# A change to a kernel

A Trainium2 kernel in Tile for eight cores. Each change is traced through the code before it is run; then its result is given, and at the end why.

## The inputs

From the reference program:

~~~python
kernel_name = 'mk_macaron_d1_jaxref_r8_17dc33'
~~~

The reference program's inputs, by name, type and shape, before any split over the cores:

~~~text
L0_attn_x: bfloat16 [8, 512, 128]
L0_attn_W_attn: bfloat16 [384, 128]
L0_attn_W_proj: bfloat16 [128, 128]
L0_attn_lora_attn_A: bfloat16 [128, 64]
L0_attn_lora_attn_B: bfloat16 [64, 384]
L0_attn_lora_proj_A: bfloat16 [128, 64]
L0_attn_lora_proj_B: bfloat16 [64, 128]
L0_attn_bn_gamma: bfloat16 [384]
L0_attn_bn_beta: bfloat16 [384]
L0_ffn_gate_w: bfloat16 [32, 128]
L0_ffn_gate_up_w: bfloat16 [32, 128, 128]
L0_ffn_down_w: bfloat16 [32, 128, 64]
~~~

## The kernel

This version passes the check below. Parts that the changes do not touch are left out, as marked.

~~~python
import concourse.bass as bass
import concourse.tile as tile
from concourse import mybir
from concourse.libnrt import PhysicalAddress, get_dma_mask_from_physical, logical_to_physical_core_id
from concourse.masks import make_identity
F32 = mybir.dt.float32
BF16 = mybir.dt.bfloat16
ALU = mybir.AluOpType
ACT = mybir.ActivationFunctionType
AX = mybir.AxisListType
PSUM = bass.MemoryType.PSUM
EPS = 1e-5
NEG = -1.0e30
P = 128
def input_shard_spec():
    eight = ("core_a", "core_b", "hbm")
    return {"L0_attn_x": (eight, None, None),
            "L0_ffn_gate_up_w": (None, eight, None),
            "L0_ffn_down_w": (None, None, eight)}
def kernel(tc, ins, outs):
    nc = tc.nc
    x_in = ins["L0_attn_x"]
    out = outs[0]
    groups = [list(range(8))]
    from contextlib import ExitStack
    from types import SimpleNamespace
    with ExitStack() as st:
        cst = st.enter_context(tc.sbuf_pool(name="cst", bufs=1))
        wk = st.enter_context(tc.sbuf_pool(name="wk", bufs=1))
        rot = st.enter_context(tc.sbuf_pool(name="rot", bufs=16))
        pg = st.enter_context(tc.tile_pool(name="pg", bufs=2, space=PSUM))
        pu = st.enter_context(tc.tile_pool(name="pu", bufs=2, space=PSUM))
        py = st.enter_context(tc.tile_pool(name="py", bufs=2, space=PSUM))
        pm = st.enter_context(tc.tile_pool(name="pm", bufs=2, space=PSUM))
        x_sb = cst.tile([P, 2, 2, 128], BF16, name="x_sb")
        nc.sync.dma_start(out=x_sb[:].rearrange("p h i c -> p h (i c)"),
                          in_=x_in[0].rearrange("(h p i) c -> p h (i c)", h=2, i=2))
        wgu = cst.tile([P, 2, 2, 128], BF16, name="wgu")
# ... lines 39 to 42 left out
        gate_sb = cst.tile([32, 128], BF16, name="gate_sb")
        nc.sync.dma_start(out=gate_sb[:], in_=ins["L0_ffn_gate_w"][:, :])
        dwn = cst.tile([P, 32, 8], BF16, name="dwn")
        with nc.allow_non_contiguous_dma("short rows"):
            nc.sync.dma_start(out=dwn[:], in_=ins["L0_ffn_down_w"].rearrange("e h d -> h e d"))
        wat = cst.tile([P, 3, 128], BF16, name="wat")
        la = cst.tile([P, 64], BF16, name="la")
        lb = cst.tile([64, 384], BF16, name="lb")
        wpr = cst.tile([P, 128], BF16, name="wpr")
        pa = cst.tile([P, 64], BF16, name="pa")
        pb = cst.tile([64, 128], BF16, name="pb")
        gam = cst.tile([P, 3], BF16, name="gam")
        bet = cst.tile([P, 3], BF16, name="bet")
        def load_attn():
            nc.sync.dma_start(out=wat[:], in_=ins["L0_attn_W_attn"].rearrange("(i j) c -> i j c", j=3))
            nc.sync.dma_start(out=la[:], in_=ins["L0_attn_lora_attn_A"][:, :])
            nc.sync.dma_start(out=lb[:], in_=ins["L0_attn_lora_attn_B"][:, :])
            nc.sync.dma_start(out=wpr[:], in_=ins["L0_attn_W_proj"][:, :])
            nc.sync.dma_start(out=pa[:], in_=ins["L0_attn_lora_proj_A"][:, :])
            nc.sync.dma_start(out=pb[:], in_=ins["L0_attn_lora_proj_B"][:, :])
            with nc.allow_non_contiguous_dma("gamma/beta"):
                nc.sync.dma_start(out=gam[:], in_=ins["L0_attn_bn_gamma"].rearrange("(g p) -> p g", p=P))
                nc.sync.dma_start(out=bet[:], in_=ins["L0_attn_bn_beta"].rearrange("(g p) -> p g", p=P))
        nc.scalar.preload_act_table_set("natural_log_exp_and_others")
        ident = cst.tile([P, 128], BF16, name="ident")
        make_identity(nc, ident[:])
        cmat = cst.tile([P, 128], BF16, name="cmat")
        nc.gpsimd.tensor_scalar_add(cmat[:], ident[:], -1.0 / 128)
        epsb = cst.tile([P, 1], F32, name="epsb")
        nc.gpsimd.memset(epsb[:], EPS)
        mhalf = cst.tile([P, 4], F32, name="mhalf")
        nc.gpsimd.memset(mhalf[:], -0.5)
        msk = cst.tile([P, 2, 2, 128], BF16, name="msk")
        def mask_part(n):
            if n == 0:
                nc.gpsimd.memset(msk[:], 0.0)
                return
            i, k = (n - 1) // 2, (n - 1) % 2
            nc.gpsimd.affine_select(out=msk[:, i, k, :], in_=msk[:, i, k, :], pattern=[[-1, 128]],
                                    compare_op=ALU.is_ge, fill=NEG, base=(0 if k <= i else -1),
                                    channel_multiplier=1)
        wT = [cst.tile([P, 8, 2, 128], BF16, name=f"wT{t}") for t in range(2)]
        dT = cst.tile([P, 8, 2, 128], BF16, name="dT")
        myw = [cst.tile([P, 2, 128], BF16, name=f"myw{t}") for t in range(2)]
        myd = cst.tile([P, 2, 128], BF16, name="myd")
        def prep_w(t, copy):
            ps = (pg, pu)[t].tile([P, 2, 128], BF16, tag="gu"[t], name=f"wt{t}")
            for b in range(2):
                nc.tensor.transpose(ps[:, b, :], wgu[:, t, b, :], ident[:])
            copy(myw[t][:], ps[:])
        pd = pg.tile([P, 2, 128], BF16, tag="g")
        def prep_d_pe():
            dwv = dwn[:].rearrange("h e (k b) -> h b (e k)", k=4)
            for b in range(2):
                nc.tensor.transpose(pd[:, b, :], dwv[:, b, :], ident[:])
        def share(cc, sem, dst, src):
            return cc.remote_dma_broadcast_einops(
                dst[:].rearrange("p r b h -> p r (b h)"), src[:].rearrange("p b h -> p (b h)"),
                remote_sem=sem, repeat="R p f -> S p R f")
        def ln_stats(src, n, nm):
            st6 = wk.tile([P, n, 6], F32, name="st6" + nm)
            mv = wk.tile([P, n, 2], F32, name="mv" + nm)
            for i in range(n):
                nc.vector.bn_stats(out=st6[:, i, :], in_=src[i])
            for i in range(n):
                nc.vector.bn_aggr(out=mv[:, i, :], in_=st6[:, i, :])
            return mv
        def ln_rstd(mv, n, nm, on_act):
            rs = wk.tile([P, n], F32, name="rs" + nm)
            nmr = wk.tile([P, n], F32, name="nmr" + nm)
            if on_act:
                lv = wk.tile([P, n], F32, name="lv" + nm)
                nc.scalar.activation(lv[:], mv[:, :, 1], ACT.Ln, bias=epsb[:])
                nc.scalar.activation(rs[:], lv[:], ACT.Exp, scale=-0.5)
            else:
                ve = wk.tile([P, n], F32, name="ve" + nm)
                nc.vector.tensor_scalar_add(ve[:], mv[:, :, 1], EPS)
                nc.gpsimd.tensor_tensor(rs[:], ve[:], mhalf[:, :n], op=ALU.pow)
            return rs, nmr
        def ln_nmr(mv, rs, nmr):
            nc.vector.scalar_tensor_tensor(nmr[:], mv[:, :, 0], -1.0, rs[:], op0=ALU.mult, op1=ALU.mult)
        def ln_apply(src, mv, rs, nmr, o, zT, nm, engs=("dve", "act")):
            z = wk.tile([P, 2, 128], BF16, name="z" + nm)
            def norm():
                for i in range(2):
                    k = o + i
                    if engs[i] == "act":
                        nc.scalar.activation(z[:, i, :], src[k], ACT.Identity, bias=nmr[:, k:k + 1],
                                             scale=rs[:, k:k + 1])
                    else:
                        eng = nc.vector if engs[i] == "dve" else nc.gpsimd
                        eng.tensor_scalar(z[:, i, :], src[k], mv[:, k, 0:1], rs[:, k:k + 1],
                                          op0=ALU.subtract, op1=ALU.mult)
            pz = []
            def turn():
                pz.append(pm.tile([P, 2, 128], BF16, tag="m", name="pz" + nm))
                for i in range(2):
                    nc.tensor.transpose(pz[0][:, i, :], z[:, i, :], ident[:])
            def keep(copy):
                copy(zT, pz[0][:].rearrange("p i t -> p (i t)"))
            def flip(copy=nc.vector.tensor_copy):
                turn()
                keep(copy)
            flip.turn, flip.keep = turn, keep
            return norm, flip
        gateT = cst.tile([P, 32], BF16, name="gateT")
        gateC = cst.tile([P, 2, 32], BF16, name="gateC")
        def router(n, nm, zTs, gT, use_exp, rs=None):
            r = {}
            def logits():
                r["pl"] = pl = pm.tile([P, n, 32], F32, tag="m", name="pl" + nm)
                for i in range(n):
                    for k, g in enumerate(gT):
                        nc.tensor.matmul(pl[:, i, :], zTs[i // 2][:, (i % 2) * 128:(i % 2 + 1) * 128], g,
                                         start=(k == 0), stop=(k == len(gT) - 1))
            def maxes():
                pl = r["pl"]
                r["m8"] = m8 = wk.tile([P, n, 8], F32, name="m8" + nm)
                r["rep"] = wk.tile([P, n, 32], F32, name="rep" + nm)
                r["lg"] = lg = wk.tile([P, n, 32], F32, name="lg" + nm)
                r["wbs"] = [None] * (n // 2)
                for i in range(n):
                    nc.vector.max(out=m8[:, i, :], in_=pl[:, i, :])
            def shift():
                pl, m8, lg = r["pl"], r["m8"], r["lg"]
                if rs is not None:
                    for i in range(n):
                        nc.vector.tensor_scalar(lg[:, i, :], pl[:, i, :], m8[:, i, 0:1], rs[:, i:i + 1],
                                                op0=ALU.subtract, op1=ALU.mult)
                else:
                    nc.vector.tensor_tensor(lg[:], pl[:], m8[:, :, 0:1].to_broadcast([P, n, 32]), op=ALU.subtract)
            def top8():
                maxes()
                shift()
            def match():
                for i in range(n):
                    nc.vector.match_replace(out=r["rep"][:, i, :], in_to_replace=r["m8"][:, i, :],
                                            in_values=r["pl"][:, i, :], imm_value=NEG)
            def act():
                r["ex"] = ex = wk.tile([P, n, 32], F32, name="ex" + nm)
                if use_exp:
                    r["ins"] = nc.scalar.activation(ex[:], r["lg"][:], ACT.Exp)
                else:
                    r["th"] = th = wk.tile([P, n, 32], F32, name="th" + nm)
                    r["ins"] = nc.scalar.activation(th[:], r["lg"][:], ACT.Tanh, scale=0.5)
            def denom(eng=nc.gpsimd):
                r["dn"] = dn = wk.tile([P, n, 32], F32, name="dn" + nm)
                eng.tensor_scalar(dn[:], r["th"][:], -1.0, 1.0, op0=ALU.mult, op1=ALU.add)
            def quot():
                nc.vector.reciprocal(r["dn"][:], r["dn"][:])
            def numer():
                nc.vector.scalar_tensor_tensor(r["ex"][:], r["th"][:], 1.0, r["dn"][:], op0=ALU.add, op1=ALU.mult)
            def mask():
                ex = r["ex"]
                nc.vector.scalar_tensor_tensor(ex[:], r["rep"][:], 0.1 * NEG, ex[:], op0=ALU.is_lt, op1=ALU.mult)
            def total():
                r["sm"] = sm = wk.tile([P, n], F32, name="sm" + nm)
                nc.vector.tensor_reduce(out=sm[:], in_=r["ex"][:], axis=AX.X, op=ALU.add)
            def inverse():
                nc.vector.reciprocal(r["sm"][:], r["sm"][:])
            def expand(hh):
                r["cbx", hh] = cbx = wk.tile([P, 2, 32, 4], BF16, name=f"cbx{nm}{hh}")
                for i in range(2):
                    nc.vector.tensor_scalar(cbx[:, i], r["ex"][:, 2 * hh + i].unsqueeze(2).to_broadcast([P, 32, 4]),
                                            r["sm"][:, 2 * hh + i:2 * hh + i + 1], None, op0=ALU.mult)
            def turn(hh):
                r["pw", hh] = pw = pm.tile([P, 2, 128], BF16, tag="m", name=f"pw{nm}{hh}")
                for i in range(2):
                    nc.tensor.transpose(pw[:, i, :], r["cbx", hh][:, i].rearrange("p e k -> p (e k)"), ident[:])
            def keep(hh, copy=nc.vector.tensor_copy):
                r["wbs"][hh] = wbc = wk.tile([P, 256], BF16, name=f"wbc{nm}{hh}")
                copy(wbc[:], r["pw", hh][:].rearrange("p i t -> p (i t)"))
            def spread(hh):
                turn(hh)
                keep(hh)
            return SimpleNamespace(**{k: v for k, v in locals().items() if callable(v)}, r=r)
        def ffn_front(jj, zT, act_u):
            g = pg.tile([P, 2, 256], F32, tag="g")
            u = pu.tile([P, 2, 256], F32, tag="u")
# ... lines 222 to 225 left out
            s = rot.tile([P, 2, 256], BF16, tag="s")
            nc.scalar.activation(s[:], g[:], ACT.Silu)
            if act_u:
                ub = rot.tile([P, 2, 256], BF16, tag="ub")
# ... lines 230 to 232 left out
        def ffn_t(s, u):
            t = rot.tile([P, 2, 256], BF16, tag="t")
            nc.vector.tensor_tensor(t[:], s[:], u[:], op=ALU.mult)
            return t
        def ffn_h(t, wbc, pool_h):
            h = rot.tile([P, 2, 256], BF16, tag="h")
            eng = nc.gpsimd if pool_h else nc.vector
            eng.tensor_tensor(h[:], t[:], wbc[:].unsqueeze(1).to_broadcast([P, 2, 256]), op=ALU.mult)
            return h
        def ffn_y(jj, h, y, first, last):
            for b in range(2):
                for i in range(2):
                    nc.tensor.matmul(y[:, i, :], h[:, b, i * 128:(i + 1) * 128], dT[:, jj, b, :],
                                     start=(first and jj == 0 and b == 0 and i == 0),
                                     stop=last, skip_group_check=True)
        ORDERED = {mybir.EngineType.PE, mybir.EngineType.DVE, mybir.EngineType.Activation}
        ALL4 = ORDERED | {mybir.EngineType.Pool}
        def ffn_stream(zTs, wbs, y, started, hooks, pool_h, act_u, lag, h_from=(0, 0), mid={}, late={}):
            fs, ts, hs = [], [], {}
            for n in range(-1, 20):
# ... lines 253 to 273 left out
        def ffn_list(seq, zTs, wbs, y, started, ops, pool_h, act_u):
            g, u, sv, tv, hv = {}, {}, {}, {}, {}
            names = seq.split()
            down = [[k for k in names if k[0] == "Y" and int(k[1:]) // 8 == h] for h in range(2)]
            for k in names:
                if k in ops:
                    ops[k]()
                    continue
                kind, n = k[0], int(k[1:])
                jj, h = n % 8, n // 8
                if kind in "GU":
                    ps = (pg if kind == "G" else pu).tile([P, 2, 256], F32, tag=kind.lower(), name=f"{kind}{n}")
                    for b in range(2):
                        nc.tensor.matmul(ps[:, b, :], wT[jj % 2][:, 4 * (kind == "U") + jj // 2, b, :], zTs[h],
                                         start=True, stop=True)
                    (g if kind == "G" else u)[n] = ps
                elif kind == "S":
                    sv[n] = rot.tile([P, 2, 256], BF16, tag="s", name="s")
                    nc.scalar.activation(sv[n][:], g[n][:], ACT.Silu)
                elif kind == "B":
                    ub = rot.tile([P, 2, 256], BF16, tag="ub")
                    nc.scalar.copy(ub[:], u[n][:])
                    u[n] = ub
                elif kind == "T":
                    tv[n] = ffn_t(sv[n], u[n])
                elif kind == "H":
                    hv[n] = ffn_h(tv[n], wbs()[h], n in pool_h)
                else:
                    first, last = k == down[h][0] and not started, k == down[h][-1]
                    for b in range(2):
                        for i in range(2):
                            nc.tensor.matmul(y[h][:, i, :], hv[n][:, b, i * 128:(i + 1) * 128], dT[:, jj, b, :],
                                             start=(first and b == 0 and i == 0), stop=last, skip_group_check=True)
        x_t = [x_sb[:, 0, 0, :], x_sb[:, 0, 1, :], x_sb[:, 1, 0, :], x_sb[:, 1, 1, :]]
        xT = wk.tile([P, 512], BF16, name="xT")
        zTa = [wk.tile([P, 256], BF16, name=f"zTa{h}") for h in range(2)]
        ys = [py.tile([P, 2, 128], F32, tag="y", name=f"y1{h}") for h in range(2)]
        warm = pg.tile([P, 128], F32, tag="g", name="warm")
        def busy(n, w=None, cols=128):
            for _ in range(n):
                if w is None:
                    nc.tensor.matmul(warm[:], ident[:], ident[:], start=True, stop=True)
                else:
                    nc.tensor.matmul(w[:, :cols], ident[:], xT[:, :cols], start=True, stop=True)
        order = tc.manual_schedule(engines=ALL4)
        order.__enter__()
        st6 = wk.tile([P, 4, 6], F32, name="st6a")
        mv = wk.tile([P, 4, 2], F32, name="mva")
        busy(3)
        px = pm.tile([P, 4, 128], BF16, tag="m")
# ... lines 324 to 330 left out
        ps = pm.tile([P, 32], BF16, tag="m")
# ... lines 332 to 334 left out
        pc = pu.tile([P, 32], F32, tag="u")
# ... lines 336 to 340 left out
        rs, nmr = ln_rstd(mv, 4, "a", True)
# ... lines 342 to 352 left out
        nc.vector.tensor_scalar_mul(myd[:], pd[:], 0.5)
        r1.match()
        with tc.collective(replica_groups=groups, shared_outs=[wT[0][:], wT[1][:], dT[:]], sems=3) as cc:
            sems = cc.sems
            incs = [share(cc, sems[t], wT[t], myw[t]) for t in range(2)]
            an1()
            incs.append(share(cc, sems[2], dT, myd))
            trigger = cc.last_trigger
            cc.wait_inc(sems[0], incs[0], acquire=[wT[0][:]])
            cc.wait_inc(sems[1], incs[1], acquire=[wT[1][:]])
            cc.wait_inc(sems[2], incs[2], acquire=[dT[:]])
        with tc.issue_after(trigger.ins):
            load_attn()
        r1.act()
        ld0 = nc.scalar.preload_act_table_set("silu_and_others")
        for h in range(2):
            nc.tensor.matmul(ys[h][:].rearrange("p i c -> p (i c)"), ident[:],
                             x_sb[:, h].rearrange("p i c -> p (i c)"),
                             start=True, stop=False, skip_group_check=True)
        busy(5)
        wmT = cst.tile([P, 128, 3], BF16, name="wmT")
        wcT = cst.tile([P, 128], BF16, name="wcT")
        wmTf = wmT[:].rearrange("p i j -> p (i j)")
        lpT = cst.tile([64, 2, 128], BF16, name="lpT")
        wmpT = cst.tile([P, 128], BF16, name="wmpT")
        pw_ = {}
        def prep_a0():
            pw_["a0"] = ps = pm.tile([64, 2, 128], BF16, tag="m", name="wa0")
            nc.tensor.transpose(ps[:, 0, :], la[:], ident[:])
            nc.tensor.transpose(ps[:, 1, :], pa[:], ident[:])
        def prep_a1():
            pw_["a1"] = ps = pm.tile([P, 3, 128], F32, tag="m", name="wa1")
            for j in range(3):
                nc.tensor.matmul(ps[:, j, :], wat[:, j, :], ident[:], start=True, stop=False)
                nc.tensor.matmul(ps[:, j, :], lb[:, j * 128:(j + 1) * 128], lpT[:, 0, :], start=False, stop=True)
        def prep_p1():
            ps = pm.tile([P, 128], F32, tag="m")
            nc.tensor.matmul(ps[:], wpr[:], ident[:], start=True, stop=False)
            nc.tensor.matmul(ps[:], pb[:], lpT[:, 1, :], start=False, stop=True)
            nc.scalar.copy(wmpT[:], ps[:])
        def prep_p2():
            ps = pm.tile([P, 128], F32, tag="m")
            nc.tensor.matmul(ps[:], wpr[:], wmpT[:], start=True, stop=True)
            nc.scalar.copy(wcT[:], ps[:])
        gqk = cst.tile([P, 2], F32, name="gqk")
        gbv = cst.tile([P, 2], F32, name="gbv")
        vp = [wk.tile([P, 2, 130], BF16, name=f"vp{h}") for h in range(2)]
        def prep_bn():
            nc.gpsimd.tensor_tensor(gqk[:, 0:1], gam[:, 0:1], gam[:, 1:2], op=ALU.mult)
            nc.gpsimd.tensor_tensor(gqk[:, 1:2], bet[:, 0:1], gam[:, 1:2], op=ALU.mult)
            nc.gpsimd.tensor_scalar_mul(gqk[:], gqk[:], float(128 ** -0.5))
            nc.gpsimd.tensor_copy(gbv[:, 0:1], gam[:, 2:3])
            nc.gpsimd.tensor_copy(gbv[:, 1:2], bet[:, 2:3])
            for h in range(2):
                nc.gpsimd.memset(vp[h][:, :, 128:129], 1.0)
        xq = wk.tile([P, 512], F32, name="xq")
        xkv = wk.tile([P, 2, 512], BF16, name="xkv")
        bst = wk.tile([P, 3, 2, 6], F32, name="bst")
        zTb = [wk.tile([P, 256], BF16, name=f"zTb{h}") for h in range(2)]
        ps_ = {}
        def project(h, c):
            pool, tag = ((pm, "m"), ((pg, "g"), (pg, "g"), (pu, "u"))[c])[h]
            ps_[h, c] = ps = pool.tile([P, 256], F32, tag=tag, name=f"qkv{h}{c}")
            nc.tensor.matmul(ps[:], wmTf[:, c * 128:(c + 1) * 128], zTb[h][:], start=True, stop=True)
        def evacuate(h, c):
            dst = xq[:, h * 256:(h + 1) * 256] if c == 0 else xkv[:, c - 1, h * 256:(h + 1) * 256]
            nc.scalar.copy(dst, ps_[h, c][:])
        def count(h, c):
            nc.vector.bn_stats(out=bst[:, c, h, :], in_=ps_[h, c][:])
        st2, mv2, ve2, rs2, nm2, zb = ([wk.tile([P] + d, t, name=f"{q}{h}") for h in range(2)] for q, d, t in (
            ("st2", [2, 6], F32), ("mv2", [2, 2], F32), ("ve2", [2], F32), ("rs2", [2], F32), ("nm2", [2], F32),
            ("zb", [2, 128], BF16)))
        def stats2(h):
            for i in range(2):
                nc.vector.bn_stats(out=st2[h][:, i, :], in_=ys[h][:, i, :])
        def aggr2(h):
            for i in range(2):
                nc.vector.bn_aggr(out=mv2[h][:, i, :], in_=st2[h][:, i, :])
        def var2(h):
            nc.vector.tensor_scalar_add(ve2[h][:], mv2[h][:, :, 1], EPS)
        def rstd2(h, on_pool):
            if on_pool:
                nc.gpsimd.tensor_tensor(rs2[h][:], ve2[h][:], mhalf[:, :2], op=ALU.pow)
            else:
                nc.scalar.activation(ve2[h][:], mv2[h][:, :, 1], ACT.Ln, bias=epsb[:])
                nc.scalar.activation(rs2[h][:], ve2[h][:], ACT.Exp, scale=-0.5)
        def shift2(h):
            ln_nmr(mv2[h], rs2[h], nm2[h])
        def norm2(h, i, on_act):
            if on_act:
                nc.scalar.activation(zb[h][:, i, :], ys[h][:, i, :], ACT.Identity, bias=nm2[h][:, i:i + 1],
                                     scale=rs2[h][:, i:i + 1])
            else:
                nc.vector.tensor_scalar(zb[h][:, i, :], ys[h][:, i, :], mv2[h][:, i, 0:1], rs2[h][:, i:i + 1],
                                        op0=ALU.subtract, op1=ALU.mult)
        def turn2(h):
            ps_[h, "z"] = ps = pm.tile([P, 2, 128], BF16, tag="m", name=f"pzb{h}")
            for i in range(2):
                nc.tensor.transpose(ps[:, i, :], zb[h][:, i, :], ident[:])
        def keep2(h, copy):
            copy(zTb[h][:], ps_[h, "z"][:].rearrange("p i t -> p (i t)"))
        w1 = []
        def filler():
            if not w1:
                w1.append(pu.tile([P, 512], F32, tag="u", name="w1"))
            busy(1, w1[0], 512)
        SEQ1 = (
            "mask tot f1 U2 G2 c1 U4 msk0 inv S2 x0 G4 msk1 pw0 S4 wbc0 a0 G9 S9 x1 G5 S5 T2 U9 T4 pw1 G6 S6 "
            "wbc1 H2 U5 G15 H4 T9 U6 T5 S15 G1 S1 Y2 U15 T6 G3 U1 H6 a0c T15 S3 G14 Y4 S14 U3 T1 T3 G13 U14 "
            "G8 T14 S13 S8 H9 H15 Y6 U10 G10 U8 H5 B10 H14 H3 Y9 G0 U0 S10 S0 Y3 B0 T8 T10 U13 H1 msk2 T13 "
            "G11 H10 S11 H13 Y5 U11 T0 Y1 H8 G7 B11 U7 H0 S7 G12 Y8 S12 U12 B12 T11 Y0 Y14 T7 H11 H7 T12 Y10 "
            "H12 bnp Y15 Y7 st0 Y13 Y11 load ag0 Y12 rs0 st1 ag1 a1 bz bz nz01 rs1 nz00 nm1 a1c nz11 fz0 bz "
            "nz10 fz1 cz0 msk3 pq0 cz1 pq1 nq0 nq1 pk1 pv1 nv1 eq0 eq1 ev1 nk1 pk0 ek1 nk0 pv0 ek0 nv0 msk4 "
            "ev0 ")
        stages = dict(
            f1=af1.turn, c1=lambda: af1.keep(nc.vector.tensor_copy), mask=r1.mask, tot=r1.total, inv=r1.inverse,
            x0=lambda: r1.expand(0), x1=lambda: r1.expand(1), pw0=lambda: r1.turn(0), pw1=lambda: r1.turn(1),
            wbc0=lambda: r1.keep(0, nc.scalar.copy), wbc1=lambda: r1.keep(1, nc.scalar.copy),
            bnp=prep_bn, bz=filler, a0=prep_a0, a0c=lambda: nc.scalar.copy(lpT[:], pw_["a0"][:]), a1=prep_a1,
            a1c=lambda: nc.scalar.copy(wmT[:].rearrange("p i j -> p j i"), pw_["a1"][:]),
            load=lambda: nc.scalar.preload_act_table_set("natural_log_exp_and_others"))
        for n in range(5):
            stages[f"msk{n}"] = lambda n=n: mask_part(n)
        for h in range(2):
            stages.update({f"st{h}": lambda h=h: stats2(h), f"ag{h}": lambda h=h: aggr2(h),
                           f"ve{h}": lambda h=h: var2(h), f"rs{h}": lambda h=h: rstd2(h, (0, 0)[h]),
                           f"nm{h}": lambda h=h: shift2(h), f"fz{h}": lambda h=h: turn2(h),
                           f"cz{h}": lambda h=h: keep2(h, (nc.scalar.copy, nc.vector.tensor_copy)[h])})
            for i in range(2):
                stages[f"nz{h}{i}"] = lambda h=h, i=i: norm2(h, i, ((0, 0), (1, 0))[h][i])
            for c, k in enumerate("qkv"):
                stages.update({f"p{k}{h}": lambda h=h, c=c: project(h, c), f"n{k}{h}": lambda h=h, c=c: count(h, c),
                               f"e{k}{h}": lambda h=h, c=c: evacuate(h, c)})
        ffn_list(SEQ1, [zTa[0][:], zTa[1][:]], lambda: r1.r["wbs"], ys, True, stages, (2, 4, 6, 9, 10, 11, 13, 14, 15), (0, 10, 11, 12))
        w2 = pu.tile([P, 512], F32, tag="u", name="w2")
        busy(2, w2, 512)
        prep_p1()
        busy(1, w2, 512)
        prep_p2()
        busy(7, w2, 512)
        every = wk.tile([P, 8, 3, 12], F32, name="every")
        with tc.collective(replica_groups=groups, shared_outs=[every[:]], sems=1) as cc:
            (recv,) = cc.sems
            inc = cc.remote_dma_broadcast_einops(
                every[:].rearrange("p r c s -> p r (c s)"), bst[:].rearrange("p c h s -> p (c h s)"),
                remote_sem=recv, repeat="R p f -> S p R f")
            cc.wait_inc(recv, inc, acquire=[every[:]])
        x1 = [wk.tile([P, 2, 128], F32, name=f"x1{h}") for h in range(2)]
        for h in range(2):
            nc.scalar.copy(x1[h][:], ys[h][:])
        gs = wk.tile([P, 3, 2], F32, name="gs")
        for c in range(2):
            nc.vector.bn_aggr(out=gs[:, c, :], in_=every[:, :, c, :])
        mneg = wk.tile([P, 1], F32, name="mneg")
        nc.vector.tensor_scalar_mul(mneg[:], gs[:, 0, 0:1], -1.0)
        nc.vector.bn_aggr(out=gs[:, 2, :], in_=every[:, :, 2, :])
        var = wk.tile([P, 3], F32, name="var")
        rstd = wk.tile([P, 3], F32, name="rstd")
        for sl in (slice(0, 2), slice(2, 3)):
            nc.scalar.activation(var[:, sl], gs[:, sl, 1], ACT.Ln, bias=epsb[:])
            nc.scalar.activation(rstd[:, sl], var[:, sl], ACT.Exp, scale=-0.5)
        qa = wk.tile([P, 1], F32, name="qa")
        nc.vector.scalar_tensor_tensor(qa[:], rstd[:, 0:1], rstd[:, 1:2], gqk[:, 0:1], op0=ALU.mult, op1=ALU.mult)
        qt = wk.tile([P, 1], F32, name="qt")
        nc.vector.tensor_tensor(qt[:], rstd[:, 1:2], gqk[:, 1:2], op=ALU.mult)
        qb = wk.tile([P, 1], F32, name="qb")
        nc.vector.scalar_tensor_tensor(qb[:], mneg[:], qa[:], qt[:], op0=ALU.mult, op1=ALU.add)
        qe = [wk.tile([P, 256], BF16, name=f"qe{h}") for h in range(2)]
        nc.vector.tensor_scalar(qe[0][:], xq[:, 0:256], qa[:], qb[:], op0=ALU.mult, op1=ALU.add)
        nc.scalar.activation(qe[1][:], xq[:, 256:512], ACT.Identity, bias=qb[:], scale=qa[:])
        av = wk.tile([P, 1], F32, name="av")
        nc.gpsimd.tensor_tensor(av[:], rstd[:, 2:3], gbv[:, 0:1], op=ALU.mult)
        wca = wk.tile([P, 128], BF16, name="wca")
        nc.gpsimd.tensor_scalar(wca[:], wcT[:], av[:], None, op0=ALU.mult)
        bv = wk.tile([P, 1], F32, name="bv")
        nc.gpsimd.tensor_scalar(bv[:], gs[:, 2, 0:1], av[:], gbv[:, 1:2], op0=ALU.mult, op1=ALU.subtract)
        bvb = wk.tile([P, 128], BF16, name="bvb")
        nc.gpsimd.tensor_scalar(bvb[:], bv[:].to_broadcast([P, 128]), -1.0, None, op0=ALU.mult)
        x2 = [wk.tile([P, 2, 128], F32, name=f"x2{h}") for h in range(2)]
        at = [{} for _ in range(4)]
        spool = ((pg, "g"), (pg, "g"), (pu, "u"), (pu, "u"))
        def a_scores(k):
            h, i = k // 2, k % 2
            n = 256 * (h + 1)
            pool, tag = spool[k]
            at[k]["ss"] = ss = pool.tile([P, 512], F32, tag=tag, name=f"ss{k}")
            nc.tensor.matmul(ss[:, :n], qe[h][:, i * 128:(i + 1) * 128], xkv[:, 0, :n], start=True, stop=False)
            nc.tensor.matmul(ss[:, n - 256:n], ident[:], msk[:, i].rearrange("p k t -> p (k t)"),
                             start=False, stop=True)
        def a_max(k):
            n = 256 * (k // 2 + 1)
            at[k]["nm"] = nm = wk.tile([P, 1], F32, name=f"nm{k}")
            nc.vector.tensor_reduce(out=nm[:], in_=at[k]["ss"][:, :n], axis=AX.X, op=ALU.max, negate=True)
        def a_exp(k):
            n = 256 * (k // 2 + 1)
            at[k]["p"] = p = wk.tile([P, 512], BF16, name=f"p{k}")
            nc.scalar.activation(p[:, :n], at[k]["ss"][:, :n], ACT.Exp, bias=at[k]["nm"][:])
        def a_flip(k):
            n = 256 * (k // 2 + 1)
            pool, tag = spool[k]
            at[k]["pp"] = pp = pool.tile([P, 512], BF16, tag=tag, name=f"pp{k}")
            for b in range(n // 128):
                nc.tensor.transpose(pp[:, b * 128:(b + 1) * 128], at[k]["p"][:, b * 128:(b + 1) * 128], ident[:])
        def a_copy(k, copy):
            n = 256 * (k // 2 + 1)
            at[k]["pT"] = pT = wk.tile([P, 512], BF16, name=f"pT{k}")
            copy(pT[:, :n], at[k]["pp"][:, :n])
        def a_out(k):
            n = 256 * (k // 2 + 1)
            at[k]["po"] = po = pm.tile([P, 130], F32, tag="m", name=f"po{k}")
            for b in range(n // 128):
                nc.tensor.matmul(po[:, :129], at[k]["pT"][:, b * 128:(b + 1) * 128], vp[b // 2][:, b % 2, :129],
                                 start=(b == 0), stop=(b == n // 128 - 1))
        def a_recip(k):
            at[k]["ri"] = ri = wk.tile([P, 1], F32, name=f"ri{k}")
            nc.vector.reciprocal(ri[:], at[k]["po"][:, 128:129])
        def a_norm(k):
            if "ri" not in at[k]:
                a_recip(k)
            po, ri = at[k]["po"], at[k]["ri"]
            nc.vector.scalar_tensor_tensor(x2[k // 2][:, k % 2, :], po[:, 0:128], ri[:], x1[k // 2][:, k % 2, :],
                                           op0=ALU.mult, op1=ALU.add)
        vcopy = nc.vector.tensor_copy
        zTc = [wk.tile([P, 256], BF16, name=f"zTc{h}") for h in range(2)]
        src2 = [[x2[h][:, i, :] for i in range(2)] for h in range(2)]
        w3 = py.tile([P, 512], F32, tag="y", name="w3")
        a_scores(0)
        a_scores(1)
        a_max(0)
        a_max(1)
        a_scores(2)
        pv = pm.tile([P, 4, 128], F32, tag="m")
        for i in range(4):
            nc.tensor.matmul(pv[:, i, :], xkv[:, 1, i * 128:(i + 1) * 128], wca[:], start=True, stop=False)
            nc.tensor.matmul(pv[:, i, :], bvb[:], wcT[:], start=False, stop=True)
        a_exp(0)
        a_max(2)
        a_exp(1)
        a_flip(0)
        a_copy(0, vcopy)
        nc.scalar.copy(vp[0][:, :, 0:128], pv[:, 0:2, :])
        a_flip(1)
        a_scores(3)
        a_copy(1, vcopy)
        nc.scalar.copy(vp[1][:, :, 0:128], pv[:, 2:4, :])
        a_exp(2)
        a_out(0)
        a_out(1)
        a_recip(0)
        a_recip(1)
        a_norm(0)
        a_norm(1)
        a_flip(2)
        x2b = wk.tile([P, 2, 128], BF16, name="x2b")
        nc.scalar.copy(x2b[:], x2[0][:])
        a_copy(2, nc.scalar.copy)
        px2 = pm.tile([P, 2, 128], BF16, tag="m")
        busy(2, w3, 512)
        for i in range(2):
            nc.tensor.transpose(px2[:, i, :], x2b[:, i, :], ident[:])
        x2T = wk.tile([P, 256], BF16, name="x2T")
        mvc = ln_stats(src2[0], 2, "c0")
        vcopy(x2T[:], px2[:].rearrange("p i t -> p (i t)"))
        rsc = wk.tile([P, 2], F32, name="rsc0")
        lvc = wk.tile([P, 2], F32, name="lvc0")
        nc.scalar.activation(lvc[:], mvc[:, :, 1], ACT.Ln, bias=epsb[:])
        nc.scalar.activation(rsc[:], lvc[:], ACT.Exp, scale=-0.5)
        a_max(3)
        a_exp(3)
        c0 = router(2, "c0", [x2T[:]], [gateC[:, 0, :], gateC[:, 1, :]], True, rsc)
        c0.logits()
        busy(6, w3, 512)
        nf, ff = ln_apply(src2[0], mvc, rsc, None, 0, zTc[0][:], "c0", ("dve", "dve"))
        c0.top8()
        rb = {}
        def ln3b_aggr():
            rb["mv"] = mv3 = wk.tile([P, 2, 2], F32, name="mvc1")
            for i in range(2):
                nc.vector.bn_aggr(out=mv3[:, i, :], in_=rb["st"][:, i, :])
        def ln3b_stats():
            rb["st"] = wk.tile([P, 2, 6], F32, name="st6c1")
            for i in range(2):
                nc.vector.bn_stats(out=rb["st"][:, i, :], in_=src2[1][i])
        def ln3b_var():
            rb["ve"] = wk.tile([P, 2], F32, name="vec1")
            nc.vector.tensor_scalar_add(rb["ve"][:], rb["mv"][:, :, 1], EPS)
        def ln3b_pow():
            rb["rs"] = wk.tile([P, 2], F32, name="rsc1")
            nc.gpsimd.tensor_tensor(rb["rs"][:], rb["ve"][:], mhalf[:, :2], op=ALU.pow)
        def ln3b_norm():
            n, rb["flip"] = ln_apply(src2[1], rb["mv"], rb["rs"], None, 0, zTc[1][:], "c1", ("dve", "dve"))
            n()
        wb2 = [None, None]
        res = [wk.tile([P, 256], BF16, name=f"res{h}") for h in range(2)]
        allr = [wk.tile([P, 8, 256], BF16, name=f"allr{h}") for h in range(2)]
        c1 = router(2, "c1", [zTc[1][:]], [gateT[:]], False)
        nc.gpsimd.memset(allr[1][:], 0.0)
        y2 = [py.tile([P, 2, 128], F32, tag="y", name=f"y2{h}") for h in range(2)]
        def result(h):
            nc.vector.tensor_tensor(res[h][:], x2[h][:].rearrange("p i c -> p (i c)"),
                                    y2[h][:].rearrange("p i c -> p (i c)"), op=ALU.add)
        def send(h):
            return cc.remote_dma_broadcast_einops(allr[h][:], res[h][:], remote_sem=cc.sems[h],
                                                  repeat="R p f -> S p R f")
        def store(h, inc):
            cc.wait_inc(cc.sems[h], inc, acquire=[allr[h][:]])
            nc.sync.dma_start(
                out=out.rearrange("r (h p i) c -> h p r (i c)", h=2, i=2)[h], in_=allr[h][:])
        incs2 = []
        SEQ2 = (
            "exp0 f3 out2 copy3 zA match0 load fA recip2 norm2 out3 cA U7 B7 G4 mask0 total0 recip3 G1 U6 "
            "inv0 U4 S4 B6 norm3 stB G0 x0 agB ve T4 pow S1 pw0 U1 G2 wbc0 T1 S0 H4 zB U0 S2 G3 S3 T0 U2 fB "
            "G7 H1 T2 G5 cB log1 S7 Y4 U5 U3 H2 S5 max1 G15 T7 B5 G6 sub1 H7 tanh dn Y1 T3 U11 S15 Y2 H0 G9 "
            "Y7 U10 S6 B11 rec1 S9 match1 G11 mul1 H3 B10 T5 mask1 Y0 U9 S11 H5 G10 tot1 Y5 U15 T6 B9 H6 inv1 "
            "Y3 S10 x1 T11 pw1 T15 G8 U12 Y6 wbc1 T10 H15 U14 H11 S8 G12 res0 T9 B12 Y15 U8 G14 B14 Y11 H10 "
            "S12 U13 T8 T12 send0 H9 G13 S14 T14 Y10 B13 H8 Y9 S13 H14 Y8 Y14 T13 H12 Y12 H13 Y13 ")
        stages = dict(
            exp0=c0.act, load=lambda: nc.scalar.preload_act_table_set("silu_and_others"),
            zA=nf, fA=ff.turn, cA=lambda: ff.keep(vcopy),
            f3=lambda: a_flip(3), copy3=lambda: a_copy(3, nc.scalar.copy), match0=c0.match, mask0=c0.mask,
            total0=c0.total, inv0=c0.inverse, x0=lambda: c0.expand(0), pw0=lambda: c0.turn(0),
            wbc0=lambda: c0.keep(0, nc.scalar.copy),
            out2=lambda: a_out(2), recip2=lambda: a_recip(2), norm2=lambda: a_norm(2),
            out3=lambda: a_out(3), recip3=lambda: a_recip(3), norm3=lambda: a_norm(3),
            stB=ln3b_stats, agB=ln3b_aggr, ve=ln3b_var, pow=ln3b_pow, zB=ln3b_norm,
            fB=lambda: rb["flip"].turn(), cB=lambda: rb["flip"].keep(nc.scalar.copy),
            log1=c1.logits, max1=c1.maxes, sub1=c1.shift, match1=c1.match, tanh=c1.act,
            dn=lambda: c1.denom(nc.gpsimd), rec1=c1.quot, mul1=c1.numer,
            mask1=c1.mask, tot1=c1.total, inv1=c1.inverse, x1=lambda: c1.expand(0),
            pw1=lambda: c1.turn(0), wbc1=lambda: c1.keep(0, nc.scalar.copy),
            res0=lambda: result(0), send0=lambda: incs2.append(send(0)))
        with tc.collective(replica_groups=groups, shared_outs=[allr[0][:], allr[1][:]], sems=2) as cc:
          ffn_list(SEQ2, [zTc[0][:], zTc[1][:]], lambda: [c.r.get("wbs", [None])[0] for c in (c0, c1)], y2, False, stages,
                   (0, 1, 2, 3, 4, 6, 9, 11, 12), (5, 6, 7, 9, 10, 11, 12, 13, 14))
          result(1)
          order.__exit__(None, None, None)
          store(0, incs2[0])
          for arm in tc.SwitchCoreId([mybir.EngineType.Pool], n=512):
# ... lines 691 to 693 left out
              if rank == 0:
                  nc.gpsimd.tensor_copy(allr[1][:, 0, :], res[1][:])
                  cc.wait_inc(cc.sems[1], sum(bin(m).count("1") for m in masks[1:]), acquire=[allr[1][:]])
              else:
                  to = PhysicalAddress.from_phys(cores[0], node_id=arm.node_id_4)
                  cc.remote_dma(allr[1][:, rank, :], res[1][:], remote_sem=cc.sems[1], pid=to.pnc,
                                routing_id=to.rid, dma_engine_mask=masks[rank])
          nc.sync.dma_start(out=out.rearrange("r (h p i) c -> h p r (i c)", h=2, i=2)[1], in_=allr[1][:])
~~~

## The check

Each version is built for the chip and then run in the instruction-level simulator with its race detector on. The run must end, and the outputs must be finite and agree with the reference within bounds. A version can fail by a data race, a semaphore race, a deadlock, NaN or inf, wrong values, a read of memory that it has not written, or a refusal by the build. The simulator fills memory that was never written with NaN and refuses most reads of bytes that still belong to an earlier tile. Tile gives a tile its slot at its first write; tiles of one tag take their slots in the order in which the code first writes them, while other ready work may be reordered; a deadlock over slots is found when the kernel is built.

## Change 1, to the kernel above

~~~diff
--- before.py
+++ after.py
@@ -499,7 +499,7 @@
             cc.wait_inc(recv, inc, acquire=[every[:]])
         x1 = [wk.tile([P, 2, 128], F32, name=f"x1{h}") for h in range(2)]
         for h in range(2):
-            nc.scalar.copy(x1[h][:], ys[h][:])
+            nc.vector.tensor_copy(x1[h][:], ys[h][:])
         gs = wk.tile([P, 3, 2], F32, name="gs")
         for c in range(2):
             nc.vector.bn_aggr(out=gs[:, c, :], in_=every[:, :, c, :])
@@ -518,16 +518,22 @@
         qb = wk.tile([P, 1], F32, name="qb")
         nc.vector.scalar_tensor_tensor(qb[:], mneg[:], qa[:], qt[:], op0=ALU.mult, op1=ALU.add)
         qe = [wk.tile([P, 256], BF16, name=f"qe{h}") for h in range(2)]
-        nc.vector.tensor_scalar(qe[0][:], xq[:, 0:256], qa[:], qb[:], op0=ALU.mult, op1=ALU.add)
-        nc.scalar.activation(qe[1][:], xq[:, 256:512], ACT.Identity, bias=qb[:], scale=qa[:])
+        def a_query(h, on_act):
+            if on_act:
+                nc.scalar.activation(qe[h][:], xq[:, 256 * h:256 * h + 256], ACT.Identity, bias=qb[:], scale=qa[:])
+            else:
+                nc.vector.tensor_scalar(qe[h][:], xq[:, 256 * h:256 * h + 256], qa[:], qb[:], op0=ALU.mult, op1=ALU.add)
         av = wk.tile([P, 1], F32, name="av")
         nc.gpsimd.tensor_tensor(av[:], rstd[:, 2:3], gbv[:, 0:1], op=ALU.mult)
         wca = wk.tile([P, 128], BF16, name="wca")
-        nc.gpsimd.tensor_scalar(wca[:], wcT[:], av[:], None, op0=ALU.mult)
         bv = wk.tile([P, 1], F32, name="bv")
-        nc.gpsimd.tensor_scalar(bv[:], gs[:, 2, 0:1], av[:], gbv[:, 1:2], op0=ALU.mult, op1=ALU.subtract)
         bvb = wk.tile([P, 128], BF16, name="bvb")
-        nc.gpsimd.tensor_scalar(bvb[:], bv[:].to_broadcast([P, 128]), -1.0, None, op0=ALU.mult)
+        def a_wca():
+            nc.gpsimd.tensor_scalar(wca[:], wcT[:], av[:], None, op0=ALU.mult)
+        def a_bv():
+            nc.gpsimd.tensor_scalar(bv[:], gs[:, 2, 0:1], av[:], gbv[:, 1:2], op0=ALU.mult, op1=ALU.subtract)
+        def a_bvb():
+            nc.gpsimd.tensor_scalar(bvb[:], bv[:].to_broadcast([P, 128]), -1.0, None, op0=ALU.mult)
         x2 = [wk.tile([P, 2, 128], F32, name=f"x2{h}") for h in range(2)]
         at = [{} for _ in range(4)]
         spool = ((pg, "g"), (pg, "g"), (pu, "u"), (pu, "u"))
@@ -576,77 +582,33 @@
         zTc = [wk.tile([P, 256], BF16, name=f"zTc{h}") for h in range(2)]
         src2 = [[x2[h][:, i, :] for i in range(2)] for h in range(2)]
         w3 = py.tile([P, 512], F32, tag="y", name="w3")
-        a_scores(0)
-        a_scores(1)
-        a_max(0)
-        a_max(1)
-        a_scores(2)
-        pv = pm.tile([P, 4, 128], F32, tag="m")
-        for i in range(4):
-            nc.tensor.matmul(pv[:, i, :], xkv[:, 1, i * 128:(i + 1) * 128], wca[:], start=True, stop=False)
-            nc.tensor.matmul(pv[:, i, :], bvb[:], wcT[:], start=False, stop=True)
-        a_exp(0)
-        a_max(2)
-        a_exp(1)
-        a_flip(0)
-        a_copy(0, vcopy)
-        nc.scalar.copy(vp[0][:, :, 0:128], pv[:, 0:2, :])
-        a_flip(1)
-        a_scores(3)
-        a_copy(1, vcopy)
-        nc.scalar.copy(vp[1][:, :, 0:128], pv[:, 2:4, :])
-        a_exp(2)
-        a_out(0)
-        a_out(1)
-        a_recip(0)
-        a_recip(1)
-        a_norm(0)
-        a_norm(1)
-        a_flip(2)
-        x2b = wk.tile([P, 2, 128], BF16, name="x2b")
-        nc.scalar.copy(x2b[:], x2[0][:])
-        a_copy(2, nc.scalar.copy)
-        px2 = pm.tile([P, 2, 128], BF16, tag="m")
-        busy(2, w3, 512)
-        for i in range(2):
-            nc.tensor.transpose(px2[:, i, :], x2b[:, i, :], ident[:])
-        x2T = wk.tile([P, 256], BF16, name="x2T")
-        mvc = ln_stats(src2[0], 2, "c0")
-        vcopy(x2T[:], px2[:].rearrange("p i t -> p (i t)"))
-        rsc = wk.tile([P, 2], F32, name="rsc0")
-        lvc = wk.tile([P, 2], F32, name="lvc0")
-        nc.scalar.activation(lvc[:], mvc[:, :, 1], ACT.Ln, bias=epsb[:])
-        nc.scalar.activation(rsc[:], lvc[:], ACT.Exp, scale=-0.5)
-        a_max(3)
-        a_exp(3)
-        c0 = router(2, "c0", [x2T[:]], [gateC[:, 0, :], gateC[:, 1, :]], True, rsc)
-        c0.logits()
-        busy(6, w3, 512)
-        nf, ff = ln_apply(src2[0], mvc, rsc, None, 0, zTc[0][:], "c0", ("dve", "dve"))
-        c0.top8()
-        rb = {}
-        def ln3b_aggr():
-            rb["mv"] = mv3 = wk.tile([P, 2, 2], F32, name="mvc1")
+        def a_value():
+            at[0]["pv"] = pv = pm.tile([P, 4, 128], F32, tag="m", name="pv")
+            for i in range(4):
+                nc.tensor.matmul(pv[:, i, :], xkv[:, 1, i * 128:(i + 1) * 128], wca[:], start=True, stop=False)
+                nc.tensor.matmul(pv[:, i, :], bvb[:], wcT[:], start=False, stop=True)
+        def a_keep(h, copy):
+            copy(vp[h][:, :, 0:128], at[0]["pv"][:, 2 * h:2 * h + 2, :])
+        st3, mv3, ve3, rs3 = ([wk.tile([P] + d, F32, name=f"{q}{h}") for h in range(2)] for q, d in (
+            ("st3", [2, 6]), ("mv3", [2, 2]), ("ve3", [2]), ("rs3", [2])))
+        def stats3(h):
             for i in range(2):
-                nc.vector.bn_aggr(out=mv3[:, i, :], in_=rb["st"][:, i, :])
-        def ln3b_stats():
-            rb["st"] = wk.tile([P, 2, 6], F32, name="st6c1")
+                nc.vector.bn_stats(out=st3[h][:, i, :], in_=x2[h][:, i, :])
+        def aggr3(h):
             for i in range(2):
-                nc.vector.bn_stats(out=rb["st"][:, i, :], in_=src2[1][i])
-        def ln3b_var():
-            rb["ve"] = wk.tile([P, 2], F32, name="vec1")
-            nc.vector.tensor_scalar_add(rb["ve"][:], rb["mv"][:, :, 1], EPS)
-        def ln3b_pow():
-            rb["rs"] = wk.tile([P, 2], F32, name="rsc1")
-            nc.gpsimd.tensor_tensor(rb["rs"][:], rb["ve"][:], mhalf[:, :2], op=ALU.pow)
-        def ln3b_norm():
-            n, rb["flip"] = ln_apply(src2[1], rb["mv"], rb["rs"], None, 0, zTc[1][:], "c1", ("dve", "dve"))
-            n()
-        wb2 = [None, None]
+                nc.vector.bn_aggr(out=mv3[h][:, i, :], in_=st3[h][:, i, :])
+        def var3(h):
+            nc.vector.tensor_scalar_add(ve3[h][:], mv3[h][:, :, 1], EPS)
+        def rstd3(h, on_pool):
+            if on_pool:
+                nc.gpsimd.tensor_tensor(rs3[h][:], ve3[h][:], mhalf[:, :2], op=ALU.pow)
+            else:
+                nc.scalar.activation(ve3[h][:], mv3[h][:, :, 1], ACT.Ln, bias=epsb[:])
+                nc.scalar.activation(rs3[h][:], ve3[h][:], ACT.Exp, scale=-0.5)
+        ln3 = [ln_apply(src2[h], mv3[h], rs3[h], None, 0, zTc[h][:], f"c{h}", ("dve", "dve")) for h in range(2)]
+        rt = [router(2, f"c{h}", [zTc[h][:]], [gateT[:]], False) for h in range(2)]
         res = [wk.tile([P, 256], BF16, name=f"res{h}") for h in range(2)]
         allr = [wk.tile([P, 8, 256], BF16, name=f"allr{h}") for h in range(2)]
-        c1 = router(2, "c1", [zTc[1][:]], [gateT[:]], False)
-        nc.gpsimd.memset(allr[1][:], 0.0)
         y2 = [py.tile([P, 2, 128], F32, tag="y", name=f"y2{h}") for h in range(2)]
         def result(h):
             nc.vector.tensor_tensor(res[h][:], x2[h][:].rearrange("p i c -> p (i c)"),
@@ -660,30 +622,36 @@
                 out=out.rearrange("r (h p i) c -> h p r (i c)", h=2, i=2)[h], in_=allr[h][:])
         incs2 = []
         SEQ2 = (
-            "exp0 f3 out2 copy3 zA match0 load fA recip2 norm2 out3 cA U7 B7 G4 mask0 total0 recip3 G1 U6 "
-            "inv0 U4 S4 B6 norm3 stB G0 x0 agB ve T4 pow S1 pw0 U1 G2 wbc0 T1 S0 H4 zB U0 S2 G3 S3 T0 U2 fB "
-            "G7 H1 T2 G5 cB log1 S7 Y4 U5 U3 H2 S5 max1 G15 T7 B5 G6 sub1 H7 tanh dn Y1 T3 U11 S15 Y2 H0 G9 "
-            "Y7 U10 S6 B11 rec1 S9 match1 G11 mul1 H3 B10 T5 mask1 Y0 U9 S11 H5 G10 tot1 Y5 U15 T6 B9 H6 inv1 "
-            "Y3 S10 x1 T11 pw1 T15 G8 U12 Y6 wbc1 T10 H15 U14 H11 S8 G12 res0 T9 B12 Y15 U8 G14 B14 Y11 H10 "
-            "S12 U13 T8 T12 send0 H9 G13 S14 T14 Y10 B13 H8 Y9 S13 H14 Y8 Y14 T13 H12 Y12 H13 Y13 ")
+            "qe0 sc1 wca sc0 mx1 mx0 qe1 sc2 ex1 sc3 bv bvb pv ex0 fl1 mx2 fl0 bz bz vp1 mx3 cp0 vp0 out0 cp1 "
+            "rc0 ex2 out1 fl2 ex3 rc1 cp2 nr0 nr1 fl3 cp3 out2 st0 ag0 rs0 rc2 nr2 load out3 bz z0 rc3 nr3 f0 "
+            "c0 log0 G2 S2 st1 U2 max0 ag1 sub0 G7 ve1 tanh0 rs1 S7 U5 match0 dn0 G6 S6 G5 T2 B5 z1 rec0 f1 "
+            "U1 c1 U4 S5 mul0 log1 G0 mask0 max1 ms G1 tot0 sub1 B1 inv0 match1 U7 x0 B4 U6 T7 T6 S0 tanh1 "
+            "pw0 dn1 S1 wbc0 rec1 H7 G3 S3 G9 U9 U0 G4 H6 mul1 T1 S9 G10 B9 Y6 mask1 B0 Y7 S4 T5 U10 H2 U3 H1 "
+            "Y2 S10 tot1 H5 T0 G12 inv1 T3 Y5 B10 H0 G14 S12 U12 Y1 U14 x1 G8 S14 B12 pw1 T4 H3 H4 Y0 B14 "
+            "wbc1 S8 T9 T10 Y3 T12 U13 U8 T14 H12 Y4 B13 res0 G13 Y12 T8 S13 H9 G15 T13 Y9 send0 U11 G11 S15 "
+            "U15 H10 H14 H8 B11 S11 Y10 Y8 Y14 T15 H13 Y13 T11 H15 H11 Y15 Y11 ")
         stages = dict(
-            exp0=c0.act, load=lambda: nc.scalar.preload_act_table_set("silu_and_others"),
-            zA=nf, fA=ff.turn, cA=lambda: ff.keep(vcopy),
-            f3=lambda: a_flip(3), copy3=lambda: a_copy(3, nc.scalar.copy), match0=c0.match, mask0=c0.mask,
-            total0=c0.total, inv0=c0.inverse, x0=lambda: c0.expand(0), pw0=lambda: c0.turn(0),
-            wbc0=lambda: c0.keep(0, nc.scalar.copy),
-            out2=lambda: a_out(2), recip2=lambda: a_recip(2), norm2=lambda: a_norm(2),
-            out3=lambda: a_out(3), recip3=lambda: a_recip(3), norm3=lambda: a_norm(3),
-            stB=ln3b_stats, agB=ln3b_aggr, ve=ln3b_var, pow=ln3b_pow, zB=ln3b_norm,
-            fB=lambda: rb["flip"].turn(), cB=lambda: rb["flip"].keep(nc.scalar.copy),
-            log1=c1.logits, max1=c1.maxes, sub1=c1.shift, match1=c1.match, tanh=c1.act,
-            dn=lambda: c1.denom(nc.gpsimd), rec1=c1.quot, mul1=c1.numer,
-            mask1=c1.mask, tot1=c1.total, inv1=c1.inverse, x1=lambda: c1.expand(0),
-            pw1=lambda: c1.turn(0), wbc1=lambda: c1.keep(0, nc.scalar.copy),
+            wca=a_wca, bv=a_bv, bvb=a_bvb, ms=lambda: nc.gpsimd.memset(allr[1][:], 0.0), pv=a_value,
+            load=lambda: nc.scalar.preload_act_table_set("silu_and_others"), bz=lambda: busy(1, w3, 512),
             res0=lambda: result(0), send0=lambda: incs2.append(send(0)))
+        for h in range(2):
+            norm, turn = ln3[h]
+            r = rt[h]
+            stages.update({f"{k}{h}": v for k, v in dict(
+                qe=lambda h=h: a_query(h, (0, 1)[h]), vp=lambda h=h: a_keep(h, (nc.scalar.copy, nc.scalar.copy)[h]),
+                st=lambda h=h: stats3(h), ag=lambda h=h: aggr3(h), ve=lambda h=h: var3(h),
+                rs=lambda h=h: rstd3(h, (0, 1)[h]), z=norm, f=turn.turn,
+                c=lambda h=h, turn=turn: turn.keep((vcopy, vcopy)[h]), log=r.logits, max=r.maxes, sub=r.shift,
+                match=r.match, tanh=r.act, dn=lambda h=h, r=r: r.denom((nc.gpsimd, nc.gpsimd)[h]),
+                rec=r.quot, mul=r.numer, mask=r.mask, tot=r.total, inv=r.inverse, x=lambda r=r: r.expand(0),
+                pw=lambda r=r: r.turn(0), wbc=lambda h=h, r=r: r.keep(0, (nc.scalar.copy, nc.scalar.copy)[h])).items()})
+        for k in range(4):
+            stages.update({f"{n}{k}": lambda g=g, k=k: g(k) for n, g in dict(
+                sc=a_scores, mx=a_max, ex=a_exp, fl=a_flip, out=a_out, rc=a_recip, nr=a_norm).items()})
+            stages[f"cp{k}"] = lambda k=k: a_copy(k, (vcopy, vcopy, nc.scalar.copy, nc.scalar.copy)[k])
         with tc.collective(replica_groups=groups, shared_outs=[allr[0][:], allr[1][:]], sems=2) as cc:
-          ffn_list(SEQ2, [zTc[0][:], zTc[1][:]], lambda: [c.r.get("wbs", [None])[0] for c in (c0, c1)], y2, False, stages,
-                   (0, 1, 2, 3, 4, 6, 9, 11, 12), (5, 6, 7, 9, 10, 11, 12, 13, 14))
+          ffn_list(SEQ2, [zTc[0][:], zTc[1][:]], lambda: [r.r.get("wbs", [None])[0] for r in rt], y2, False, stages,
+                   (0, 1, 2, 4, 7, 9, 13, 14), (0, 1, 4, 5, 9, 10, 11, 12, 13, 14))
           result(1)
           order.__exit__(None, None, None)
           store(0, incs2[0])
~~~

### Trace

1. Hunks in order.
 (a) `x1[h]` copies out of `ys[h]` move from ScalarE to VectorE (tag "y", 2 banks).
 (b) `qe`, `wca`, `bv`, `bvb` become functions `a_query`, `a_wca`, `a_bv`, `a_bvb`.
 (c) The straight-line attention block is removed. `a_value`, `a_keep`, `stats3`/`aggr3`/`var3`/`rstd3`, `ln3`, `rt` are added. The `x2T`/`gateC` router goes. `memset(allr[1])` leaves its place before the collective.
 (d) `SEQ2` and `stages` are rewritten, and all of it now runs inside `tc.collective(... sems=2)`. Tags touched: g, u, m, y (2 slots each), and s, ub, t, h (16 slots each).

2. Hunk (a). `nc.vector.tensor_copy(x1[h][:], ys[h][:])` has one fp32 PSUM input and an SBUF output, so it is legal. `ys` holds its final sums after SEQ1's last Y. Tag y then goes `ys0, ys1, w3, y2[0], y2[1]`. `w3` is first written at the first `bz`, after the copies. `y2[0]` is first written at Y6 and takes `ys1`'s slot. `y2[1]` starts at Y12 and takes `w3`'s; the last `bz` precedes `z0`. No wait points backward.

3. Hunk (b), who writes before who reads. The list begins `qe0 sc1 wca sc0 mx1 mx0 qe1 sc2 ex1 sc3 bv bvb pv`. `sc1` and `sc0` read `qe[0]`, and `sc2` and `sc3` read `qe[1]`. `pv` reads `wca` and `bvb`, and `bvb` reads `bv`; each comes earlier. `av` is still written outside, before the list. GpSimd touches only SBUF in these four.

4. Attention, tags g and u. Tag g takes ss1, ss0, pp1, pp0. pp1 (`fl1`) needs ss1 done: `mx1`, `ex1` come before. pp0 needs `mx0`, `ex0`: before. Tag u takes w2, ss2, ss3, pp2, pp3. `fl2` needs `mx2`, `ex2`; `fl3` needs `mx3`, `ex3`. The order `ex2 out1 fl2 ex3 ... fl3` satisfies both.

5. Tag m, every tile: pv, po0, po1, po2, po3, pz0, pl0, pz1, pl1, pw0, pw1.
 po1 needs pv's readers: `vp1` and `vp0` precede `out1`.
 po2 needs `rc0 nr0`; po3 needs `rc1 nr1`; both precede.
 pz0 (`f0`) needs `rc2 nr2`; pl0 (`log0`) needs `rc3 nr3`: line 2 ends `rc3 nr3 f0`.
 pz1 (`f1`) needs `c0`. pl1 (`log1`) needs `max0 sub0 match0`: all are in line 3, and `log1` is in line 4.
 pw0 needs `c1`; pw1 needs `max1 sub1 match1`. All hold.
 Data: `out0` reads `vp[0]` columns 0 to 127 (`vp0`), the ones at 128 from `prep_bn`, and `pT0` (`cp0`). `out2` and `out3` also need `vp1`, `cp2`, `cp3`: present.

6. FFN tag g order: G2 G7 G6 G5 G0 G1 G3 G9 G4 G10 G12 G14 G8 G13 G15 G11, sixteen distinct. G2 and G7 need `cp1` and `cp0`. From there each needs the S of the one two back: G6 S2, G5 S7, G0 S6, G1 S5, G3 S0, G9 S1, G4 S3, G10 S9, G12 S4, G14 S10, G8 S12, G13 S14, G15 S8, G11 S13. Each S stands earlier in the string.

7. Tag u order: U2 U5 U1 U4 U7 U6 U9 U0 U10 U3 U12 U14 U13 U8 U11 U15. U2 and U5 need `cp2`, `cp3`. Then U1 needs T2, U4 B5, U7 B1, U6 B4, U9 T7, U0 T6, U10 B9, U3 B0, U12 B10, U14 T3, U13 B12, U8 B14, U11 B13, U15 T8. Tightest is `x0 B4 U6`; it and `Y4 B13 ... U11` both hold. So the list order itself is a valid sequential run, and engines following it cannot form a slot cycle.

8. T, H, Y. Every T follows its S and its U or B, for example `S13 ... T13` and `U15 ... T15`. H0 to H7 all stand after `wbc0`; H12 and the others of half 1 stand after `wbc1`. Half 0 is Y6 Y7 Y2 Y5 Y1 Y0 Y3 Y4, then `res0`; half 1 is Y12 Y9 Y10 Y8 Y14 Y13 Y15 Y11, then `result(1)`. `first` is found from `down[h][0]`, so Y6 and Y12 carry `start` at b=0, i=0. The other columns find cleared bits and overwrite, as the Trainium skill's PSUM page states for one `first_mm` in a bank. The two halves have separate banks.
 Tag ub: 4 tiles in SEQ1 and 10 here, 14 of 16. Tags s, t, h wrap onto SEQ1 tiles already consumed.

9. Does the new router for half 0 compute the same thing? It uses `zTc[0]` with `gateT` and `use_exp` False, so ex = (1+th)/(1−th) with th = tanh(lg/2), which is exp(lg). Since lg ≤ 0, dn ≥ 1. The chain `max0 sub0 tanh0 match0 dn0 rec0 mul0 mask0 tot0 inv0 x0 pw0 wbc0` is in order, and chain 1 likewise. `gateT`'s writer is in left-out lines, but half 1 already read it. Does any Ln or Exp fall after `load`? `rs0` is the last on ScalarE and precedes it; `rs1` is the GpSimd pow, after `ve1`.

10. Python bindings. `turn` and `r` are bound by defaults or as bound attributes; `z=norm` is evaluated in its own trip. `c0`, `c1`, `rb`, `wb2` have no printed reader left. Keys such as `rs0`/`rc0`/`rec0` and `mx0`/`max0` differ. New wk names (`st30`, `mv31`, `rs30`, `thc0`, `dnc0`) repeat none printed, and growth is a few hundred bytes, against `x2b` and `x2T` removed.

11. The moved memset. `memset(allr[1][:], 0.0)` now lies inside the collective whose `shared_outs` includes `allr[1]`. If the collective tells peers at entry that `allr[1]` may be written, can a peer's `cc.remote_dma(allr[1][:, rank, :] ...)` meet core A's memset? Where that signal is emitted is not printed, so another chain is needed.
 In the rank 0 arm, under `SwitchCoreId([Pool])`, `cc.wait_inc` runs, so `wait_inc` runs on GpSimd. `store(0, incs2[0])`, with its wait on `sems[0]`, is written before the switch, and its count covers every core's `send0`.
 On core A, `ms` stands before H7 (7 is in the pool list) on the GpSimd queue. Each Q7 core goes through its instructions in order, and an instruction completes only when all eight cores are done, by the Trainium skill's GPSIMD page. So H7's completion covers the memset.
 Then H7 → Y7 → Y4 → `res0` → `send0` → peer's wait on `sems[0]` → peer's write of `allr[1]`. The memset is ordered first. The own-core `tensor_copy(allr[1][:, 0, :])` is a Tile-tracked write after it.

12. Weighing. Slots, data order, start flags, tables and names all close. The riskiest new access is the memset of `allr[1]` inside the collective. It is closed by `store(0, incs2[0])` ahead of the switch, provided the wait sits on GpSimd as the arm indicates. The residual doubt is a data race there; the forecast is a pass.

Verdict before the run: it passes the check (chance of passing: 77 in 100).

### Result

The version failed with a data race.

~~~text
concourse.bass_interp.WorkerRaceCondition: Worker process crashed during simulation: 1 (exit code 1)
Worker 1 raised bass_rust.RaceCondition: Multi-core race on allr1_750: prior op issued by core 0, current op issued by core 3 (detected on core 0)
WRITE(allr1_750) without proper synchronization with prior op WRITE(allr1_750) which is core 0 Pool instruction #40, but this WRITE is only synchronized with core 0 Pool instructions through #28.
Prior Instruction I-945 :  PL Memset wait:S[DMAHOSTGEN2_88]>=32 out=[dt.bfloat16@allr1_750_set:[[2048, 128], [1, 2048]]] mode=Const constant=0  update:S[Pool_88]++1 layer=timed_kernel
Current Instruction I-1231 :  PL RemoteDMAHostgenTriggerAnt wait:S[monotonic_255]>=R[Pool_monotonic_255_cnt] out=[dt.bfloat16@allr1_750_set+768:[[2048, 128], [1, 256]]] in=[dt.bfloat16@res1_748_set:[[256, 128], [1, 256]]] local_sem_update=SyncUpdate(sync_type='semaphore', id=107, ant_name='DMAHOSTGEN0_88', update_mode='sem-add-imm', update_value=16, update_reg=None) dma_engine_masks=[65535] alu_ops=[0] n_srcs=[1] n_dsts=[1] dst_core_ids=[4] dst_routing_ids=[0] dst_write_sems=[106] dst_write_sem_names=['collective_5_88'] src_core_ids=[256] src_read_sems=[256] src_read_sem_names=['']  layer=time [cut]
Prior Instruction Traceback:
File "kernel.py", line 653, in kernel
ffn_list(SEQ2, [zTc[0][:], zTc[1][:]], lambda: [r.r.get("wbs", [None])[0] for r in rt], y2, False, stages,
File "kernel.py", line 280, in ffn_list
ops[k]()
File "kernel.py", line 634, in <lambda>
wca=a_wca, bv=a_bv, bvb=a_bvb, ms=lambda: nc.gpsimd.memset(allr[1][:], 0.0), pv=a_value,
Current Instruction Traceback:
File "kernel.py", line 667, in kernel
cc.remote_dma(allr[1][:, rank
~~~

## Trying a fix

The prior write is core 0's Pool instruction #40, I-945, `memset(allr[1][:], 0.0)` from the new key `ms`; the current one is core 3's `cc.remote_dma`, I-1231, into `allr1_750_set+768`, row 3 × 256. Core 3 is ordered only after core 0's Pool instructions through #28. The message is cut at `layer=time` and at `allr[1][:, rank`. Step 11's chain breaks at `store(0, incs2[0])`: `wait_inc` only declares a count and holds no engine, so core 3 can write before core 0 clears, and its row may be zeroed. The change moved the clear inside the collective that shares `allr[1]`. It must precede the collective, whose entry likely tells peers that the buffer is free. A blocking wait would hold Pool instead. `allr[0]`, `wT`, `dT` and `every` have no printed local write.

~~~diff
--- before.py
+++ after.py
@@ -610,4 +610,5 @@
         res = [wk.tile([P, 256], BF16, name=f"res{h}") for h in range(2)]
         allr = [wk.tile([P, 8, 256], BF16, name=f"allr{h}") for h in range(2)]
+        nc.gpsimd.memset(allr[1][:], 0.0)
         y2 = [py.tile([P, 2, 128], F32, tag="y", name=f"y2{h}") for h in range(2)]
         def result(h):
@@ -626,5 +627,5 @@
             "rc0 ex2 out1 fl2 ex3 rc1 cp2 nr0 nr1 fl3 cp3 out2 st0 ag0 rs0 rc2 nr2 load out3 bz z0 rc3 nr3 f0 "
             "c0 log0 G2 S2 st1 U2 max0 ag1 sub0 G7 ve1 tanh0 rs1 S7 U5 match0 dn0 G6 S6 G5 T2 B5 z1 rec0 f1 "
-            "U1 c1 U4 S5 mul0 log1 G0 mask0 max1 ms G1 tot0 sub1 B1 inv0 match1 U7 x0 B4 U6 T7 T6 S0 tanh1 "
+            "U1 c1 U4 S5 mul0 log1 G0 mask0 max1 G1 tot0 sub1 B1 inv0 match1 U7 x0 B4 U6 T7 T6 S0 tanh1 "
             "pw0 dn1 S1 wbc0 rec1 H7 G3 S3 G9 U9 U0 G4 H6 mul1 T1 S9 G10 B9 Y6 mask1 B0 Y7 S4 T5 U10 H2 U3 H1 "
             "Y2 S10 tot1 H5 T0 G12 inv1 T3 Y5 B10 H0 G14 S12 U12 Y1 U14 x1 G8 S14 B12 pw1 T4 H3 H4 Y0 B14 "
@@ -632,5 +633,5 @@
             "U15 H10 H14 H8 B11 S11 Y10 Y8 Y14 T15 H13 Y13 T11 H15 H11 Y15 Y11 ")
         stages = dict(
-            wca=a_wca, bv=a_bv, bvb=a_bvb, ms=lambda: nc.gpsimd.memset(allr[1][:], 0.0), pv=a_value,
+            wca=a_wca, bv=a_bv, bvb=a_bvb, pv=a_value,
             load=lambda: nc.scalar.preload_act_table_set("silu_and_others"), bz=lambda: busy(1, w3, 512),
             res0=lambda: result(0), send0=lambda: incs2.append(send(0)))
~~~

The clear again precedes the collective, as in the version that passed, so the signal that admits peers to `allr[1]` comes after it. On the Pool queue it now lies between `av` and `wca`, and it depends on nothing that the list produces. No tile, slot or count changes. The remaining risk is a fault that the race hid: values from the new half 0 router, or another unordered access late in the run. Neither shows in the printed lines, so a pass is likely. Chance of passing: 89 in 100.

The patched version passed the check.

The run confirms that the race is gone with the clear before the collective; how entry admits peers stays an inference, and the patched version was not run on a chip. The patch cures the fault and adds no wait inside the list. It gives up the late place of `ms` among the GpSimd operations, so the clear now precedes `wca`. No other printed place needs mending.

## Why change 1 failed

A default `cc.wait_inc` executes nothing and orders this core's later accesses to its `acquire` buffers. Before the change, entering the collective after the memset put the peers' writes of `allr[1]` behind it. The change put the memset after that entry, and nothing else orders a peer's send after it.

On a chip only the checker objects: core 0's memset precedes H7, while core 3 sends after its whole second FFN. That is a timing margin, not an order, and was not run on a chip.

The trace in hindsight. Step 11 went wrong. It asked the right question about the moved memset, then closed it with "so `wait_inc` runs on GpSimd", inferred from the call standing under `SwitchCoreId([Pool])`.

The links H7, Y7, Y4, `res0`, `send0` are in the code. The last link, "peer's wait on `sems[0]` → peer's write of `allr[1]`", does not exist: that wait acquires `allr[0]`, and the peer's send reads `res[1]`.

Step 11 also said that the emission point of the entry signal is not printed, and went on without it. The printed code gave a hint: the earlier version put the memset before the collective with `allr[1]` in `shared_outs`, and the diff moved it inside. Step 12 repeated the mistake with its "provided the wait sits on GpSimd". The slot, tag and Y orders in steps 4 to 8 hold, and the patched version leaves them as they were.

To carry over. When a local write to a buffer in `shared_outs` moves inside its `tc.collective`, check that it is ordered against every remote write of the same bytes: before that write, or after a wait that acquires the buffer. A default `cc.wait_inc` on another buffer gives by itself no such order to a peer's send that does not depend on that buffer.
